# Triangle multiplication, triangle attention, transition and involution on a pair map

A Trainium2 kernel in raw Bass, and a series of changes to it. Each change is traced through the code, then its result is given.

The kernel runs two triangle products, two attention passes, a two-layer transition and a 25-tap involution on one 128-partition map, with one instruction stream per engine in a block. The tensor engine writes eight PSUM banks; the scalar and vector engines take the results to SBUF, GPSIMD scales the attention probabilities and applies the attention gates, and DMAs restack rows. Each attention loops over 16 tiles, with transposes 3 steps and value products 4 steps behind the scores. Hand-placed semaphores order the engines; `shared` maps both passes of a stage to one semaphore, and `at` adds the first pass's raises from `RAISES`, or 2 where it has no entry. Many buffers are views of one tensor, such as `hid`, `zr` and `zhi` on `og`, so a view's reuse relies on waits as well.

## The kernel

This version passes the check below. Parts that the changes do not touch are left out, as marked.

~~~python
from contextlib import ExitStack
import concourse.bass as bass
from concourse import mybir
ALU = mybir.AluOpType
ACT = mybir.ActivationFunctionType
F32 = mybir.dt.float32
F32R = mybir.dt.float32r
AX_X = mybir.AxisListType.X
N = 64
C = 32
GB = 128 // C
RB = N // GB
F = RB * N
HALF = F // 2
HB = RB // 2
H = 4
CH = C // 2
TAPS = 25
KS = 5
PAD = KS // 2
G8 = 8
PW = N + 2 * PAD
PH = RB + 2 * PAD
VEC = {}
# ... lines 25 to 34 left out
NVEC = VEC["b2"] + TAPS
TAW = 2 * 128 + GB * H + C
CONST = ("center", "mean", "ident", "bdscale", "pair")
def build_program(nc, z_rows, z_cols, vecs, consts, selrow, tm_w, tm_rows, ta_w, ta_qk, pt_w, inv_w1, inv_w2, out):
    with ExitStack() as ctx:
        def sb(name, cols, dt=F32, parts=128):
            return ctx.enter_context(nc.sbuf_tensor(name, [parts, cols], dt))
        signals = {}
        NORMS = ("tm0_ln", "tm0_lng", "tm0_lno", "tm1_ln", "tm1_lno", "ta0_ln", "ta1_ln", "pt_ln")
        RAISES = {"abproj": 8, "abtanh": 8, "ab": 8, "t": 4, "tB_act": 1, "tB_dve": 1, "bhi": 1, "braw": 32, "bias_hop": 16,
                  "yproj": 8, "y_act": 4, "y_dve": 4, "fill": 16, "fill_act": 16, "opened": 8, "xhi": 1, "xlo": 1, "xstacked": 16 * GB * 4}
        RAISES.update({k: 16 for k in ("scores", "max", "shifted", "exp", "sum", "rinv", "probs", "ptrans", "PT", "av", "avout", "og")})
        def shared(name):
            for norm in NORMS:
                if name == norm + "_xn":
                    return "ln_xn", 2 * [n for n in NORMS if n not in LN_BIAS_FOLDED].index(norm)
                if name.startswith(norm + "_"):
                    return "ln_" + name[len(norm) + 1:], 2 * NORMS.index(norm)
            for kind in ("tm", "ta"):
                if name[:2] == kind and name[2] in "01" and name[3] == "_":
                    return kind + name[3:], int(name[2]) * RAISES.get(name[4:], 2)
            return name, 0
        def sig(name):
            name = shared(name)[0]
            if name not in signals:
                signals[name] = ctx.enter_context(nc.semaphore(name))
            return signals[name]
        def at(name, count):
            return shared(name)[1] + count
        psum = ctx.enter_context(nc.psum_tensor("psum", [128, 8 * HALF], F32))
# ... lines 65 to 74 left out
        def V(name):
            return vec[:, VEC[name]:VEC[name] + 1]
        def K(name):
            i = CONST.index(name)
            return cst[:, 128 * i:128 * i + 128]
# ... lines 80 to 90 left out
        Y = sb("Y", H * F)
# ... lines 92 to 101 left out
        NE = 4
        soft = sb("soft", 8 * HALF)
        E_ = [soft[:, i * HALF:(i + 1) * HALF] for i in range(NE)]
        PN = [soft[:, i * HALF:(i + 1) * HALF] for i in (4, 5)]
        PT = [soft[:, i * HALF:(i + 1) * HALF] for i in (6, 7)]
# ... lines 107 to 127 left out
        perm = [vals[:, 0:F], vals[:, F:2 * F], gate]
        arrive = [vals[:, 2 * F:3 * F], vals[:, 3 * F:4 * F], z1T]
        qk = soft[0:32, 0:2 * 2 * H * 128]
        rowraw = gate[0:2, :]
        rowhi = th[0:2, :].bitcast(F32R)
        ivw2raw = gth[:, 0:TAPS * 128]
        w2hi = Y[:, 0:TAPS * 128].bitcast(F32R)
        hid = [og[:, i * HALF:(i + 1) * HALF] for i in range(8)]
        xpad = soft[:, 0:PH * PW]
        zr = og[:, 2 * F:3 * F]
        zhi = og[:, 3 * F:4 * F].bitcast(F32R)
        zst = sb("zst", F, F32R)
        NPROD, NSUM = 8, 4
        prod = [gth[:, i * F:(i + 1) * F] for i in range(4)] + [vals[:, i * F:(i + 1) * F] for i in range(4)]
        psums = [lnroom[:, i * F:(i + 1) * F] for i in range(NSUM)]
        res = Y[:, 0:F]
        hop = [nc.dram_tensor(f"hop{i}", (128, F), F32, kind="Internal").ap() for i in range(3)]
        bias_hop = [nc.dram_tensor(f"bias_hop{i}", (GB * H, F), F32, kind="Internal").ap() for i in range(2)]
        def half(buf, ch):
            return buf[:, ch * HALF:(ch + 1) * HALF]
        def raw_cols(ap):
            return ap.rearrange("p (n r g) -> p n g r", n=HB, g=GB)
        def sorted_cols(ap):
            return ap.rearrange("p (n g r) -> p n g r", n=HB, g=GB)
        xpad_v = xpad[:, :].rearrange("p (a b) -> p a b", b=PW)
        def window(ch, dr, dn):
            r0 = PAD + HB * ch + dr
            return xpad_v[:, r0:r0 + HB, PAD + dn:PAD + dn + N]
        def rows8(ap):
            return ap.rearrange("p (a b) -> p a b", b=N)
        TILES = 16
        LAG_P, LAG_A = 3, 4
        def tile_of(t):
            return t // 8, 2 * (t % 8)
        YBANKS = ((2, 3, 6, 7), (0, 1, 4, 5))
        FILL_STEPS = ((), (), (), ("v0", "g0"), ("v1", "g2"), ("v2",), ("v3", "g1"), ("v4", "g3"), ("v5",),
                      ("v6", "g4"), ("v7", "g6"), ("g5",), ("g7",))
        OUT_PARTS = {True: ((0, 2, 0, RB, 8), (2, GB, 0, HB, 12), (2, GB, HB, RB, TILES)),
                     False: ((0, 2, 0, HB, 4), (0, 2, HB, RB, 8), (2, GB, 0, HB, 12), (2, GB, HB, RB, TILES))}
        OUT_STEPS = {True: (16, 18, None), False: (16, 17, 18, None)}
        FILL = [k for step in FILL_STEPS for k in step]
        def filled(kind):
            return FILL.index(kind) + 1
        def opened(kind):
            return [k for k in FILL if k[0] == "g"].index(kind) + 1
        TAP_ORDER = sorted(range(TAPS), key=lambda p: (p % KS != PAD, p))
        HEAD_SINGLES, PAIRS = 1, 12
        SUMS = [(i,) for i in range(HEAD_SINGLES)]
        SUMS += [(HEAD_SINGLES + 2 * i, HEAD_SINGLES + 2 * i + 1) for i in range(PAIRS)]
        SUMS += [(i,) for i in range(HEAD_SINGLES + 2 * PAIRS, TAPS)]
        def term_of(tap):
            return [tap in taps for taps in SUMS].index(True)
        def kern_banks(i):
            return psum[:, (2 + 2 * (i % 3)) * HALF:(4 + 2 * (i % 3)) * HALF]
        WARM_START, WARM_LN, WARM_HOP, WARM_HEAD = 3, 5, 4, 2
        WARM_TAIL, WARM_END = (0, 0, 0, 0), 2
        WARM_STEP = [1 if t in (3, 4, 5) else 0 for t in range(TILES + LAG_P)]
        WARM_TRIANGLE = 2
        LN = {
            "tm0_ln": (z0R, x, 0, (0, 1), (2, 3), "tm0_lnin", "eps5"),
            "tm0_lng": (z0T, xg, 1, (0, 1), (2, 3), "tm0_lnin", "eps5"),
            "tm0_lno": (tB, y, 0, (6, 7), (4, 5), "tm0_lnout", "eps5x16"),
            "tm1_ln": (upd, x, 0, (0, 1), (2, 3), "tm1_lnin", "eps5"),
            "tm1_lno": (tB, y, 0, (0, 1), (4, 5), "tm1_lnout", "eps5x16"),
            "ta0_ln": (upd, x, 0, (0, 1), (2, 3), "ta0_ln", "eps5"),
            "ta1_ln": (z3T, x, 0, (0, 1), (2, 3), "ta1_ln", "eps5"),
            "pt_ln": (z4T, x, 0, (0, 1), (2, 3), "pt", "eps5"),
        }
        LN_OF_SUM = ("tm1_ln", "ta0_ln")
        LN_BIAS_FOLDED = ("tm0_lno", "tm1_lno", "pt_ln")
# ... lines 198 to 225 left out
            def attention(st, s):
                stack(st, (0,), (0, 1))
                sp.wait_ge(sig(f"{st}_brow"), at(f"{st}_brow", 2))
                sp.dma_start(bias_hop[s][:, :], brow).then_inc(sig(f"{st}_bias_hop"), 16)
                stack(st, (0,), (2, 3))
                sp.wait_ge(sig(f"{st}_bias_hop"), at(f"{st}_bias_hop", 16))
                for part in range(2):
                    sp.dma_start(braw[part * N:(part + 1) * N, :].rearrange("q (h k) -> q h k", h=H),
                                 bias_hop[s].rearrange("(h g) (r k) -> (g r) h k", h=H, k=N)).then_inc(sig(f"{st}_braw"), 16)
                stack(st, (1, 2, 3))
# ... lines 236 to 245 left out
        def _(pool):
# ... lines 247 to 253 left out
            def permute(i, name, src, ready):
                pool.wait_ge(sig(ready), at(ready, 2))
                pool.tensor_copy(perm[i][:, :].rearrange("p (g n r) -> p r g n", g=GB, n=RB),
                                 src[:, :].rearrange("p (r g n) -> p r g n", g=GB, n=RB)).then_inc(sig(f"{name}_permuted"), 1)
# ... lines 258 to 270 left out
            def attention(st):
                for t in range(TILES + LAG_A):
                    if t < TILES:
                        pool.wait_ge(sig(f"{st}_rinv"), at(f"{st}_rinv", t + 1))
                        if t >= 2:
                            pool.wait_ge(sig(f"{st}_ptrans"), at(f"{st}_ptrans", t - 1))
                        pool.tensor_tensor(
                            PN[t % 2][:, :].rearrange("p (a k) -> p a k", k=N),
                            E_[t % NE][:, :].rearrange("p (a k) -> p a k", k=N),
                            rinv[:, 8 * t:8 * t + 8].unsqueeze(2).broadcast_to([128, 8, N]), ALU.mult,
                        ).then_inc(sig(f"{st}_probs"), 1)
                    if t >= LAG_A:
                        u = t - LAG_A
                        gp, r = tile_of(u)
                        pos = slice(r * N, (r + 2) * N)
                        pair = slice(2 * gp, 2 * gp + 2)
                        pool.wait_ge(sig(f"{st}_opened"), at(f"{st}_opened", opened(f"g{2 * (2 * gp + 1) + r // HB}")))
                        pool.wait_ge(sig(f"{st}_avout"), at(f"{st}_avout", u + 1))
                        pool.tensor_tensor(
                            og[:, :].rearrange("p (g f) -> p g f", g=GB)[:, pair, pos],
                            gth[:, :].rearrange("p (g f) -> p g f", g=GB)[:, pair, pos],
                            avout[u % 2][:, :].rearrange("p (g f) -> p g f", g=2), ALU.mult).then_inc(sig(f"{st}_og"), 1)
            permute(2, "z2", z2R, "tm1_z")
            settle(2, "z2", z2T)
            attention("ta0")
            attention("ta1")
            pool.wait_ge(sig("ta1_probs"), at("ta1_probs", TILES))
            pool.memset(xpad[:, :], 0.0).then_inc(sig("xpad_zero"), 1)
            for i in range(PAIRS):
# ... lines 300 to 305 left out
        def _(act):
            def squares(name):
                src, dst, sset, cb, vb, w, eps = LN[name]
                for ch in range(2):
                    act.wait_ge(sig(f"{name}_centered"), at(f"{name}_centered", ch + 1))
                    nc.scalar.activation(half(sq[sset], ch), bank[cb[ch]][:, :], ACT.Square).then_inc(sig(f"{name}_sq"), 1)
            def log_variance(name, ch):
                src, dst, sset, cb, vb, w, eps = LN[name]
                act.wait_ge(sig(f"{name}_var"), at(f"{name}_var", ch + 1))
                nc.scalar.activation(half(logv[sset], ch), bank[vb[ch]][:, :], ACT.Ln, bias=V(eps)).then_inc(sig(f"{name}_logv"), 1)
            def inverse_deviation(name, ch):
                sset = LN[name][2]
                act.wait_ge(sig(f"{name}_logv"), at(f"{name}_logv", ch + 1))
                nc.scalar.activation(half(rstd[sset], ch), half(logv[sset], ch), ACT.Exp, scale=-0.5).then_inc(sig(f"{name}_rstd"), 1)
            def deviations(name):
                for ch in range(2):
                    log_variance(name, ch)
                    inverse_deviation(name, ch)
            def layer_norm(name, then_tanh=True):
                nc.scalar.preload_act_table_set("natural_log_exp_and_others")
                squares(name)
                deviations(name)
                if then_tanh:
                    nc.scalar.preload_act_table_set("exp_and_others")
# ... lines 330 to 346 left out
            def gate_tanh(st, s):
                for ch in range(2):
                    act.wait_ge(sig(f"{st}_gproj"), at(f"{st}_gproj", ch + 1))
                    act.wait_ge(sig("halfgb"), at("halfgb", 1))
                    nc.scalar.activation(half(th, ch), bank[(2, 0)[s] + ch], ACT.Tanh, bias=halfgb[:, s:s + 1],
                                         scale=0.5).then_inc(sig(f"{st}_gtanh"), 1)
# ... lines 353 to 358 left out
            def t_back(st):
                act.wait_ge(sig(f"{st}_ttr"), at(f"{st}_ttr", 1))
                nc.scalar.activation(sorted_cols(half(tB, 0)), raw_cols(bank[2][:, :]), ACT.Copy).then_inc(sig(f"{st}_tB_act"), 1)
# ... lines 362 to 379 left out
            def attention(st, s):
                layer_norm(f"{st}_ln")
                for ch in range(2):
                    act.wait_ge(sig(f"{st}_bproj"), at(f"{st}_bproj", ch + 1))
                    nc.scalar.activation(brow[:, ch * HALF:(ch + 1) * HALF], bank[4 + ch][0:16, :],
                                         ACT.Copy).then_inc(sig(f"{st}_brow"), 1)
                for ch in range(2):
                    for h in (0, 2):
                        act.wait_ge(sig(f"{st}_yproj"), at(f"{st}_yproj", 4 * ch + h + 1))
                        nc.scalar.activation(half(Y[:, h * F:(h + 1) * F], ch), bank[YBANKS[ch][h]],
                                             ACT.Copy).then_inc(sig(f"{st}_y_act"), 1)
                def fill(kind):
                    n = int(kind[1])
                    act.wait_ge(sig(f"{st}_fill"), at(f"{st}_fill", filled(kind)))
                    src = bank[6 + FILL.index(kind) % 2]
                    if kind[0] == "g":
                        op = nc.scalar.activation(gth[:, n * HALF:(n + 1) * HALF], src, ACT.Tanh,
                                                  bias=halfgb[:, 2 + s:3 + s], scale=0.5)
                    else:
                        op = nc.scalar.activation(vals[:, n * HALF:(n + 1) * HALF], src, ACT.Copy)
                    op.then_inc(sig(f"{st}_fill_act"), 1)
                def values_out(u):
                    act.wait_ge(sig(f"{st}_av"), at(f"{st}_av", u + 1))
                    if u >= 2:
                        act.wait_ge(sig(f"{st}_og"), at(f"{st}_og", u - 1))
                    nc.scalar.activation(
                        avout[u % 2][:, :].rearrange("p (g a q) -> p a g q", g=2, a=2),
                        psum[:, 4 * HALF:6 * HALF].rearrange("p (a f) -> p a f", a=2)[:, :, 0:128].rearrange("p a (g q) -> p a g q", g=2),
                        ACT.Copy).then_inc(sig(f"{st}_avout"), 1)
                def transposed_out(u):
                    act.wait_ge(sig(f"{st}_ptrans"), at(f"{st}_ptrans", u + 1))
                    if u >= 2:
                        act.wait_ge(sig(f"{st}_av"), at(f"{st}_av", u - 1))
                    nc.scalar.activation(PT[u % 2], bank[2 + u % 2], ACT.Copy).then_inc(sig(f"{st}_PT"), 1)
                for t in range(TILES + LAG_A):
                    if t < len(FILL_STEPS):
                        for kind in FILL_STEPS[t]:
                            fill(kind)
                    if LAG_P <= t < TILES + LAG_P:
                        transposed_out(t - LAG_P)
                    if t < TILES:
                        act.wait_ge(sig(f"{st}_shifted"), at(f"{st}_shifted", t + 1))
                        nc.scalar.activation(E_[t % NE], E_[t % NE], ACT.Exp).then_inc(sig(f"{st}_exp"), 1)
                    if t >= LAG_A:
                        values_out(t - LAG_A)
            attention("ta0", 0)
            attention("ta1", 1)
            layer_norm("pt_ln", False)
            act.wait_ge(sig("folded"), 1)
            for n in range(0, 8, 2):
                act.wait_ge(sig("pt_hproj"), at("pt_hproj", n + 1))
                nc.scalar.activation(hid[n], bank[4 + n % 4], ACT.Relu, bias=folded[:, 2:3]).then_inc(sig("pt_hact"), 1)
            act.wait_ge(sig("bn_ready"), at("bn_ready", 1))
# ... lines 433 to 440 left out
        def _(dve):
            def layer_norm(name):
                src, dst, sset, cb, vb, w, eps = LN[name]
                if name in LN_BIAS_FOLDED:
                    for ch in range(2):
                        dve.wait_ge(sig(f"{name}_rstd"), at(f"{name}_rstd", ch + 1))
                        nc.vector.scalar_tensor_tensor(half(dst, ch), bank[cb[ch]], V(w + "_w"), half(rstd[sset], ch),
                                                       ALU.mult, ALU.mult).then_inc(sig(f"{name}_x"), 1)
                    return
                for ch in range(2):
                    dve.wait_ge(sig(f"{name}_rstd"), at(f"{name}_rstd", ch + 1))
                    nc.vector.tensor_tensor(half(xn[sset], ch), bank[cb[ch]][:, :], half(rstd[sset], ch),
                                            ALU.mult).then_inc(sig(f"{name}_xn"), 1)
                    dve.wait_ge(sig(f"{name}_xn"), at(f"{name}_xn", ch + 1))
                    nc.vector.tensor_scalar(half(dst, ch), half(xn[sset], ch), V(w + "_w"), V(w + "_b"),
                                            ALU.mult, ALU.add).then_inc(sig(f"{name}_x"), 1)
            nc.vector.memset(sq[0][:, 0:256], 0.0).then_inc(sig("blank"), 1)
            dve.wait_ge(sig("in_vec"), at("in_vec", 16))
            nc.vector.tensor_scalar(halfgb[:, :], vec[:, VEC["tm0_gb"]:VEC["tm0_gb"] + 4], 0.5, None, ALU.mult).then_inc(sig("halfgb"), 1)
            dve.wait_ge(sig("in_rows"), at("in_rows", 32))
            nc.vector.tensor_copy(selr[:, :], selraw[:, :]).then_inc(sig("rows_ready"), 1)
            nc.vector.tensor_copy(rowhi[:, :], rowraw[:, :]).then_inc(sig("rows_hi"), 1)
            dve.wait_ge(sig("rows_hi"), at("rows_hi", 1))
            nc.vector.scalar_tensor_tensor(rows[:, :], rowhi.bitcast(F32), V("lo_row")[0:2, :], rowraw[:, :],
                                           ALU.mult, ALU.add).then_inc(sig("rows_ready"), 1)
            layer_norm("tm0_ln")
            dve.wait_ge(sig("in_const"), at("in_const", 16))
            nc.vector.tensor_copy(pairr[:, :], K("pair")).then_inc(sig("pair_ready"), 1)
            for s in range(2):
                dve.wait_ge(sig("qk_product"), at("qk_product", s + 1))
                nc.vector.tensor_tensor(wyh[:, s * 512:(s + 1) * 512].rearrange("p (h m) -> p h m", h=H),
                                        bank[6 + s][:, :].rearrange("p (h m) -> p h m", h=H),
                                        K("bdscale").unsqueeze(1).broadcast_to([128, H, 128]), ALU.mult).then_inc(sig("wyh_ready"), 1)
            def involution_weights():
                dve.wait_ge(sig("in_ivw2"), at("in_ivw2", 16))
                nc.vector.tensor_copy(w2hi, ivw2raw).then_inc(sig("w2_hi"), 1)
            def other_weights():
                dve.wait_ge(sig("w2_hi"), at("w2_hi", 1))
                nc.vector.scalar_tensor_tensor(w2s[:, :], w2hi.bitcast(F32), V("lo_w"), ivw2raw,
                                               ALU.mult, ALU.add).then_inc(sig("w2_ready"), 1)
            def attention_weights():
                dve.wait_ge(sig("in_taw"), at("in_taw", 16))
                for s in range(2):
                    nc.vector.tensor_scalar(wohalf[:, s * C:(s + 1) * C], taw[:, s * TAW + 272:s * TAW + 304], 0.5, None,
                                            ALU.mult).then_inc(sig("wo_ready"), 1)
                nc.vector.tensor_copy(wvghi.rearrange("p (s m) -> p s m", s=2),
                                      taw[:, :].rearrange("p (s m) -> p s m", s=2)[:, :, 0:256]).then_inc(sig("wvg_hi"), 1)
                dve.wait_ge(sig("wvg_hi"), at("wvg_hi", 1))
                nc.vector.scalar_tensor_tensor(wvg[:, :].rearrange("p (s m) -> p s m", s=2),
                                               wvghi.bitcast(F32).rearrange("p (s m) -> p s m", s=2), V("lo_q"),
                                               taw[:, :].rearrange("p (s m) -> p s m", s=2)[:, :, 0:256],
                                               ALU.mult, ALU.add).then_inc(sig("wvg_ready"), 1)
                dve.wait_ge(sig("bn_a"), at("bn_a", 1))
                nc.vector.tensor_tensor(bnscale[:, 2:3], bnscale[:, 1:2], V("bn_gamma"), ALU.mult).then_inc(sig("bn_b"), 1)
# ... lines 495 to 510 left out
            def tm_rest(st, s, g, zres, znew, others, weights):
# ... lines 512 to 521 left out
                if st == "tm0":
# ... lines 523 to 525 left out
                    for ch in range(2):
                        dve.wait_ge(sig("tm0_gtanh"), at("tm0_gtanh", ch + 1))
                        nc.vector.tensor_scalar(half(gate, ch), half(th, ch), 0.5, 0.5, ALU.mult, ALU.add).then_inc(sig("tm0_gate"), 1)
                    dve.wait_ge(sig("tm0_gate"), 2)
                dve.wait_ge(sig("folded"), 1)
# ... lines 531 to 534 left out
                for ch in range(2):
                    dve.wait_ge(sig(f"{st}_zo"), at(f"{st}_zo", ch + 1))
                    nc.vector.scalar_tensor_tensor(half(upd, ch), bank[6 + ch][:, :], folded[:, s:s + 1], half(g, ch),
                                                   ALU.add, ALU.mult).then_inc(sig(f"{st}_upd"), 1)
                for ch in range(2):
                    dve.wait_ge(sig(f"{st}_upd"), at(f"{st}_upd", ch + 1))
# ... lines 541 to 546 left out
            def attention(st, s, zres, znew, others, z_steps):
                layer_norm(f"{st}_ln")
                def residual(ch):
                    for name in others:
                        dve.wait_ge(sig(name), at(name, 1))
                    dve.wait_ge(sig(f"{st}_oproj"), at(f"{st}_oproj", ch + 1))
                    nc.vector.scalar_tensor_tensor(half(znew, ch), bank[6 + ch], V(f"{st}_ob"), half(zres, ch),
                                                   ALU.add, ALU.add).then_inc(sig(f"{st}_z"), 1)
                dve.wait_ge(sig(f"{st}_ln_x"), at(f"{st}_ln_x", 2))
                nc.vector.tensor_copy(xhi, x[:, :]).then_inc(sig(f"{st}_xhi"), 1)
                dve.wait_ge(sig(f"{st}_xhi"), at(f"{st}_xhi", 1))
                nc.vector.tensor_tensor(xlo, x[:, :], xhi.bitcast(F32), ALU.subtract).then_inc(sig(f"{st}_xlo"), 1)
                xb = xbd[:, :].rearrange("p (r a q) -> p r a q", a=2, q=N)
                for g2 in range(2):
                    nc.vector.tensor_scalar(xb[:, :, g2, :], rows8(x[:, :]), V(f"mask_g{g2}"), None,
                                            ALU.mult).then_inc(sig(f"{st}_xbd"), 1)
                for ch in range(2):
                    for h in (1, 3):
                        dve.wait_ge(sig(f"{st}_yproj"), at(f"{st}_yproj", 4 * ch + h + 1))
                        nc.vector.tensor_copy(half(Y[:, h * F:(h + 1) * F], ch), bank[YBANKS[ch][h]]).then_inc(sig(f"{st}_y_dve"), 1)
                dve.wait_ge(sig(f"{st}_braw"), at(f"{st}_braw", 32))
                nc.vector.tensor_copy(bhi[:, :], braw[:, :]).then_inc(sig(f"{st}_bhi"), 1)
                dve.wait_ge(sig(f"{st}_bhi"), at(f"{st}_bhi", 1))
                for again in range(2):
                    nc.vector.scalar_tensor_tensor(bst[:, :].rearrange("p (h a k) -> p h a k", h=H, a=2)[:, :, again, :],
                                                   bhi[:, :].bitcast(F32).rearrange("p (h k) -> p h k", h=H), V("lo_pair"),
                                                   braw[:, :].rearrange("p (h k) -> p h k", h=H), ALU.mult, ALU.add).then_inc(sig(f"{st}_bst"), 1)
                for t in range(TILES + LAG_A):
                    if t < TILES:
                        sc = bank[t % 2].rearrange("p (a k) -> p a k", k=N)
                        dve.wait_ge(sig(f"{st}_scores"), at(f"{st}_scores", t + 1))
                        nc.vector.tensor_reduce(mx[:, 8 * t:8 * t + 8], sc, AX_X, ALU.max).then_inc(sig(f"{st}_max"), 1)
                        dve.wait_ge(sig(f"{st}_max"), at(f"{st}_max", t + 1))
                        if t >= NE:
                            dve.wait_ge(sig(f"{st}_probs"), at(f"{st}_probs", t - NE + 1))
                        nc.vector.tensor_tensor(E_[t % NE].rearrange("p (a k) -> p a k", k=N), sc,
                                                mx[:, 8 * t:8 * t + 8].unsqueeze(2).broadcast_to([128, 8, N]),
                                                ALU.subtract).then_inc(sig(f"{st}_shifted"), 1)
                    if 1 <= t <= TILES:
                        u = t - 1
                        dve.wait_ge(sig(f"{st}_exp"), at(f"{st}_exp", u + 1))
                        nc.vector.tensor_reduce(rsum[:, 8 * u:8 * u + 8], E_[u % NE].rearrange("p (a k) -> p a k", k=N),
                                                AX_X, ALU.add).then_inc(sig(f"{st}_sum"), 1)
                        dve.wait_ge(sig(f"{st}_sum"), at(f"{st}_sum", u + 1))
                        nc.vector.reciprocal(rinv[:, 8 * u:8 * u + 8], rsum[:, 8 * u:8 * u + 8]).then_inc(sig(f"{st}_rinv"), 1)
                    for kind in FILL_STEPS[t - 1] if 1 <= t <= len(FILL_STEPS) else ():
                        if kind[0] == "g":
                            n = int(kind[1])
                            dve.wait_ge(sig(f"{st}_fill_act"), at(f"{st}_fill_act", filled(kind)))
                            nc.vector.tensor_scalar(gth[:, n * HALF:(n + 1) * HALF], gth[:, n * HALF:(n + 1) * HALF], 1.0, None,
                                                    ALU.add).then_inc(sig(f"{st}_opened"), 1)
                    for ch in range(2):
                        if t == z_steps[ch]:
                            residual(ch)
            attention_weights()
            attention("ta0", 0, z2T, z3T, ("z2_settled",), (TILES + LAG_A - 1, TILES + LAG_A - 1))
            attention("ta1", 1, z3T, z4T, (), (TILES + LAG_A - 1, TILES + LAG_A - 1))
            layer_norm("pt_ln")
            def relu(n):
                dve.wait_ge(sig("pt_hproj"), at("pt_hproj", n + 1))
                nc.vector.tensor_scalar(hid[n], bank[4 + n % 4], folded[:, 2:3], 0.0, ALU.add, ALU.max).then_inc(sig("pt_hdve"), 1)
            def padded_result(ch):
                dve.wait_ge(sig("xpad_zero"), at("xpad_zero", 1))
                dve.wait_ge(sig("pt_hused"), at("pt_hused", ch + 1))
                nc.vector.scalar_tensor_tensor(window(ch, 0, 0), rows8(bank[ch][:, :]), V("pt_b2"), rows8(half(z4T, ch)),
                                               ALU.add, ALU.add).then_inc(sig("pt_z"), 1)
            for n in (1, 3, 5):
                relu(n)
            padded_result(0)
            relu(7)
            padded_result(1)
            for ch in range(2):
                dve.wait_ge(sig("inv_zr"), at("inv_zr", ch + 1))
                nc.vector.tensor_copy(half(zhi, ch), half(zr, ch)).then_inc(sig("inv_zhi"), 1)
                dve.wait_ge(sig("inv_zhi"), at("inv_zhi", ch + 1))
                nc.vector.scalar_tensor_tensor(half(zst, ch), half(zhi, ch).bitcast(F32), V("lo_z"), half(zr, ch),
                                               ALU.mult, ALU.add).then_inc(sig("inv_zst"), 1)
            for i, p in enumerate(TAP_ORDER):
                if p % KS != PAD:
# ... lines 626 to 635 left out
                nc.vector.scalar_tensor_tensor(rows8(prod[i % NPROD]), rows8(kern_banks(i)),
                                               vec[:, VEC["b2"] + p:VEC["b2"] + p + 1],
                                               xpad_v[:, p % KS:p % KS + RB, p // KS:p // KS + N],
                                               ALU.add, ALU.mult).then_inc(sig("inv_prod"), 1)
        @block.tensor
        def _(pe):
            mm = nc.tensor.matmul
            def keep_warm(b, n, operand=cst):
                for _ in range(n):
                    mm(bank[b][:, 0:256], operand[:, 0:128], operand[:, 0:256], start=True, stop=True, skip_group_check=True)
            def centre(name, waits):
                src, dst, sset, cb, vb, w, eps = LN[name]
                for ch in range(2):
                    for who, count in waits[ch]:
                        pe.wait_ge(sig(who), at(who, count))
                    mm(bank[cb[ch]], K("center"), half(src, ch), start=name not in LN_OF_SUM, stop=True,
                       skip_group_check=True).then_inc(sig(f"{name}_centered"), 1)
            def centre_residual(name, residual):
                for ch in range(2):
                    mm(bank[LN[name][3][ch]], K("center"), half(residual, ch), start=True, stop=False, skip_group_check=True)
            def variance(name):
                src, dst, sset, cb, vb, w, eps = LN[name]
                for ch in range(2):
                    pe.wait_ge(sig(f"{name}_sq"), at(f"{name}_sq", ch + 1))
                    mm(bank[vb[ch]], K("mean"), half(sq[sset], ch), start=True, stop=True).then_inc(sig(f"{name}_var"), 1)
            def layer_norm(name, waits, warm=WARM_LN):
                centre(name, waits)
                variance(name)
                keep_warm(2 if name.endswith("lno") else 4, warm)
            pe.wait_ge(sig("blank"), at("blank", 1))
            keep_warm(4, WARM_START, sq[0])
            pe.wait_ge(sig("in_stats"), at("in_stats", 16))
            layer_norm("tm0_ln", ([("in_z0R_0", 16)], [("in_z0R_1", 16)]), 0)
            pe.wait_ge(sig("in_const"), at("in_const", 16))
            pe.wait_ge(sig("in_qk"), at("in_qk", 16))
            for s in range(2):
                for h in range(H):
                    q0 = s * 1024 + h * 128
                    last = mm(bank[6 + s][:, h * 128:(h + 1) * 128], qk[:, q0:q0 + 128], qk[:, q0 + 512:q0 + 640], start=True, stop=True)
                last.then_inc(sig("qk_product"), 1)
            def ab_projections(st, s, tiles):
                pe.wait_ge(sig("rows_ready"), at("rows_ready", 2))
# ... lines 678 to 688 left out
            def gate_projection(st, s, src, src_name, b0):
                for ch in range(2):
                    pe.wait_ge(sig(src_name), at(src_name, ch + 1))
                    mm(bank[b0 + ch], tmw[:, s * 768 + 512:s * 768 + 640], half(src, ch), start=True, stop=True).then_inc(sig(f"{st}_gproj"), 1)
            def triangle(st, lhs_kind):
                pe.wait_ge(sig(f"{st}_ab"), at(f"{st}_ab", 8))
                for c in range(C):
# ... lines 696 to 700 left out
                    if c % 8 == 7:
                        last.then_inc(sig(f"{st}_t"), 1)
            def triangle_back(st, s, in_gap=None):
                if st == "tm0":
                    pe.wait_ge(sig("tm0_lng_logv"), at("tm0_lng_logv", 2))
                keep_warm(2, WARM_TRIANGLE)
                pe.wait_ge(sig(f"{st}_tP_act"), at(f"{st}_tP_act", 2))
                pe.wait_ge(sig(f"{st}_tP_dve"), at(f"{st}_tP_dve", 2))
                for n in range(RB):
                    last = nc.tensor.transpose(bank[2 + n // HB][:, (n % HB) * N:(n % HB + 1) * N],
                                               tP[:, n * 128:(n + 1) * 128], K("ident")[0:64, 0:64])
                    if n % HB == HB - 1:
                        last.then_inc(sig(f"{st}_ttr"), 1)
                layer_norm(f"{st}_lno", ([(f"{st}_tB_act", 1)] + ([] if in_gap else [(f"{st}_gtanh", 2)]), [(f"{st}_tB_dve", 1)]),
                           1 if in_gap else WARM_LN)
                if in_gap:
                    in_gap()
                for ch in range(2):
                    pe.wait_ge(sig(f"{st}_lno_x"), at(f"{st}_lno_x", ch + 1))
                    mm(bank[6 + ch][:, :], tmw[:, s * 768 + 640:s * 768 + 768], half(y, ch), start=True, stop=True).then_inc(sig(f"{st}_zo"), 1)
            ab_projections("tm0", 0, range(0, 4))
            centre("tm0_lng", ([("in_z0T", 16), ("tm0_ln_x", 2)], []))
            ab_projections("tm0", 0, range(4, 8))
            variance("tm0_lng")
            triangle("tm0", 0)
            def in_gap():
                gate_projection("tm0", 0, xg, "tm0_lng_x", 2)
                pe.wait_ge(sig("in_ptw"), at("in_ptw", 16))
                for s in range(2):
                    mm(bank[0][:, s:s + 1], tmw[:, s * 768 + 640:s * 768 + 768], V(f"tm{s}_lnout_b"), start=True, stop=True,
                       skip_group_check=True)
                mm(bank[0][:, 2:3], ptw[0:C, 0:128], V("pt_b")[0:C, :], start=True, stop=True,
                   skip_group_check=True).then_inc(sig("bias_products"), 1)
# ... lines 734 to 743 left out
            def attention(st, s, swap, ln_waits):
                w0 = s * TAW
                layer_norm(f"{st}_ln", ln_waits)
                pe.wait_ge(sig("in_taw"), at("in_taw", 16))
                for ch in range(2):
# ... lines 749 to 756 left out
                def fill(kind):
# ... lines 758 to 768 left out
                    else:
                        last = mm(b, wvg[:, s * 256 + 128:s * 256 + 256], xstack[:, n * HALF:(n + 1) * HALF], start=True, stop=True)
                    last.then_inc(sig(f"{st}_fill"), 1)
                pe.wait_ge(sig(f"{st}_y_act"), at(f"{st}_y_act", 4))
                pe.wait_ge(sig(f"{st}_y_dve"), at(f"{st}_y_dve", 4))
# ... lines 774 to 799 left out
                for t in range(TILES + LAG_A):
                    if t < TILES:
# ... lines 802 to 806 left out
                        for i2 in range(2):
                            r = r0 + i2
                            last = mm(b.rearrange("p (h a k) -> p h a k", h=H, a=2)[:, :, i2, :],
                                      xbd[64 * gp:64 * gp + 64, r * 128:(r + 1) * 128],
                                      Y[64 * gp:64 * gp + 64, :].rearrange("p (h f) -> p h f", h=H)[:, :, r * N:(r + 1) * N],
                                      start=False, stop=True, skip_group_check=True)
                        last.then_inc(sig(f"{st}_scores"), 1)
                    if t < LAG_P:
                        keep_warm(4, WARM_HEAD)
# ... lines 816 to 818 left out
                    if LAG_P <= t < TILES + LAG_P:
# ... lines 820 to 824 left out
                        for k in range(4):
                            last = nc.tensor.transpose(bank[2 + u % 2][:, 128 * k:128 * k + 128],
                                                       PN[u % 2][:, 128 * k:128 * k + 128], K("ident"))
                        last.then_inc(sig(f"{st}_ptrans"), 1)
                    if t >= LAG_A:
                        u = t - LAG_A
                        gp, r0 = tile_of(u)
                        if t >= TILES:
                            pe.wait_ge(sig(f"{st}_shifted"), at(f"{st}_shifted", TILES))
                            keep_warm(0, WARM_TAIL[t - TILES])
                        pe.wait_ge(sig(f"{st}_PT"), at(f"{st}_PT", u + 1))
# ... lines 836 to 838 left out
                        for i2 in range(2):
                            for g2 in range(2):
                                for h in range(H):
# ... lines 842 to 844 left out
                                    last = mm(bank[4 + i2][C * h:C * h + C, o0:o0 + 64], vals[64 * i2:64 * i2 + 64, v0:v0 + C],
                                              PT[u % 2][64 * i2:64 * i2 + 64, p0:p0 + 64], start=True, stop=True, skip_group_check=True)
                        last.then_inc(sig(f"{st}_av"), 1)
                    out_projection(t)
                keep_warm(0, WARM_END)
# ... lines 850 to 854 left out
            def hidden(ns):
                for n in ns:
                    pe.wait_ge(sig("pt_ln_x"), at("pt_ln_x", n // 4 + 1))
                    if n >= 4:
                        pe.wait_ge(sig("pt_hdve" if n % 2 else "pt_hact"), (n - 4) // 2 + 1)
                    mm(bank[4 + n % 4], ptw[:, (n % 4) * 128:(n % 4 + 1) * 128], half(x, n // 4), start=True, stop=True,
                       ).then_inc(sig("pt_hproj"), 1)
            def second_layer(ch):
                pe.wait_ge(sig("pt_hact"), 2 * ch + 2)
                pe.wait_ge(sig("pt_hdve"), 2 * ch + 2)
                for g in range(GB):
                    last = mm(bank[ch][C * g:C * g + C, :], ptw[:, 512:512 + C], hid[4 * ch + g], start=True, stop=True,
                              skip_group_check=True)
                last.then_inc(sig("pt_hused"), 1)
            hidden((0, 1, 2, 3, 4))
            second_layer(0)
            hidden((5, 6, 7))
            keep_warm(3, 2)
            second_layer(1)
            keep_warm(4, 3)
            pe.wait_ge(sig("in_ivw1"), at("in_ivw1", 16))
            for ch in range(2):
                pe.wait_ge(sig("pt_z"), at("pt_z", ch + 1))
                mm(rows8(bank[2 + ch][:, :]), ivw1[:, :], window(ch, 0, 0), start=True, stop=True).then_inc(sig("inv_zproj"), 1)
            keep_warm(4, 5)
            pe.wait_ge(sig("w2_ready"), at("w2_ready", 1))
            pe.wait_ge(sig("inv_zst"), 2)
            pe.wait_ge(sig("inv_zr"), 2)
            LAG = 2
            kern = 0
            for j in range(len(SUMS) + LAG):
                while kern < TAPS and (j >= len(SUMS) or kern <= SUMS[j][-1]):
                    p = TAP_ORDER[kern]
                    if kern >= 3:
                        pe.wait_ge(sig("inv_prod"), kern - 2)
                    for ch in range(2):
                        last = mm(half(kern_banks(kern), ch), w2s[:, p * 128:(p + 1) * 128], half(zst, ch), start=True, stop=True)
                    last.then_inc(sig("inv_kern"), 1)
                    kern += 1
                if j < LAG:
                    continue
                taps = SUMS[j - LAG]
                if len(taps) == 2:
                    pe.wait_ge(sig("inv_sum"), j - LAG - HEAD_SINGLES + 1)
                    term = psums[(j - LAG - HEAD_SINGLES) % NSUM]
                else:
                    pe.wait_ge(sig("inv_prod"), taps[0] + 1)
                    term = prod[taps[0] % NPROD]
                for ch in range(2):
                    last = mm(bank[ch], K("ident"), half(term, ch), start=(j == LAG), stop=(j == len(SUMS) + LAG - 1))
                last.then_inc(sig("inv_acc"), 1)
def kernel(**inputs):
    import numpy as np
# ... lines 908 to 911 left out
    def blocked(m):
        return np.ascontiguousarray(m.reshape(GB, RB, N, C).transpose(0, 3, 1, 2).reshape(128, F))
    def diag(w):
        o = np.zeros((GB, C, GB, w.shape[1]), f4)
        for g in range(GB):
            o[g, :, g] = w
        return o.reshape(128, -1)
    def rep(v):
        return np.tile(v, (GB,) + (1,) * (v.ndim - 1))
    z = a["x"][0]
    vecs = np.zeros((128, NVEC), f4)
    def put(name, v):
        vecs[:, VEC[name]] = v
    def zparts(v):
        return np.tile(v, 128 // G8)
# ... lines 927 to 944 left out
    vecs[:, VEC["b2"]:VEC["b2"] + TAPS] = np.tile(a["inv_b2"].reshape(TAPS, G8).T, (128 // G8, 1))
# ... lines 946 to 952 left out
    for s in range(2):
        def columns(w):
            halves = [w[k][..., CH * ch:CH * ch + CH] for kinds in (("ap", "bp"), ("ag", "bg")) for ch in range(2) for k in kinds]
            return np.concatenate(halves, -1)
        tm_w.append(diag(columns({k: a[f"tm_{k}_w"][s] for k in ("ap", "bp", "ag", "bg")})))
        tm_w += [diag(a["tm_g_w"][s]), diag(a["tm_zo_w"][s])]
        row = np.tile(columns({k: a[f"tm_{k}_b"][s] for k in ("ap", "bp", "ag", "bg")}), GB)
        tm_rows.append(np.stack([row, row]))
    ta_w, ta_qk = [], []
    for s in range(2):
# ... lines 963 to 965 left out
        for k in ("ta_k_w", "ta_q_w"):
            w = a[k][s].reshape(C, H, C).transpose(2, 1, 0)
            ta_qk.append(np.tile(w[:, :, None, :], (1, 1, GB, 1)).reshape(C, H * 128))
# ... lines 969 to 984 left out
    for name, v in arrays.items():
        arrays[name] = np.ascontiguousarray(v)
        args.append(nc.dram_tensor(name, v.shape, F32, kind="ExternalInput").ap())
    args.append(nc.dram_tensor("result", (128, F), F32, kind="ExternalOutput").ap())
# ... lines 989 to 992 left out
~~~

## The check

Each version is built for the chip and then run in the instruction-level simulator with its race detector on. The run must end, and the outputs must be finite and agree with the reference within bounds. A version can fail by a data race (a PSUM bank conflict among them), a semaphore race, a deadlock, NaN or inf, wrong values, a read of memory that it has not written, or a refusal by the build. The simulator fills memory that was never written with NaN and refuses most reads of bytes that still belong to an earlier tile.

## Change 1, to the kernel above

~~~diff
--- before.py
+++ after.py
@@ -658,9 +658,11 @@
                 for ch in range(2):
                     pe.wait_ge(sig(f"{name}_sq"), at(f"{name}_sq", ch + 1))
                     mm(bank[vb[ch]], K("mean"), half(sq[sset], ch), start=True, stop=True).then_inc(sig(f"{name}_var"), 1)
-            def layer_norm(name, waits, warm=WARM_LN):
+            def layer_norm(name, waits, warm=None):
                 centre(name, waits)
                 variance(name)
+                if warm is None:
+                    warm = WARM_LN - 1 if name in LN_BIAS_FOLDED else WARM_LN
                 keep_warm(2 if name.endswith("lno") else 4, warm)
             pe.wait_ge(sig("blank"), at("blank", 1))
             keep_warm(4, WARM_START, sq[0])
~~~

The change makes the default `warm` of `layer_norm` on the tensor engine depend on the norm: `WARM_LN - 1` for names in `LN_BIAS_FOLDED`, `WARM_LN` otherwise. Two things are to be checked: whether every caller of `layer_norm` still hands `keep_warm` the bank and an integer count it needs, and whether no access to `bank[4]` or `bank[2]` depends for its ordering on the number of `keep_warm` matmuls.

`layer_norm` hands `warm` to `keep_warm(2 if name.endswith("lno") else 4, warm)`, where `range(n)` needs an integer. The `tm0_ln` call passes 0, and `triangle_back` passes `1 if in_gap else WARM_LN`, which is 1 or 5. A call without the argument, such as `layer_norm(f"{st}_ln", ln_waits)`, meets the new test: `ta0_ln` and `ta1_ln` get 5, and a folded name such as `pt_ln` gets 4. The bank expression is unchanged, so every caller supplies a bank and an integer.

A `keep_warm` matmul carries no wait and no `then_inc`. The signals sit on the matmuls of `centre` and `variance` before it and on later ones such as those in `hidden`, which write `bank[4]` with `start=True`. The Trainium skill's TensorE page states that matmuls start and complete in program order, so the tensor engine's writes of `bank[4]` and of `bank[2]`, which all use one row tile, keep their order for any count. The `lno` calls keep their explicit counts for `bank[2]`; a default call on a folded name drops one dummy write of `bank[4]`, and no semaphore count moves.

Verdict: it passes the check.

Result: the version passed the check.

## Change 2, on top of change 1

~~~diff
--- before.py
+++ after.py
@@ -43,7 +43,8 @@
         NORMS = ("tm0_ln", "tm0_lng", "tm0_lno", "tm1_ln", "tm1_lno", "ta0_ln", "ta1_ln", "pt_ln")
         RAISES = {"abproj": 8, "abtanh": 8, "ab": 8, "t": 4, "tB_act": 1, "tB_dve": 1, "bhi": 1, "braw": 32, "bias_hop": 16,
                   "yproj": 8, "y_act": 4, "y_dve": 4, "fill": 16, "fill_act": 16, "opened": 8, "xhi": 1, "xlo": 1, "xstacked": 16 * GB * 4}
-        RAISES.update({k: 16 for k in ("scores", "max", "shifted", "exp", "sum", "rinv", "probs", "ptrans", "PT", "av", "avout", "og")})
+        RAISES.update({k: 16 for k in ("scores", "max", "shifted", "exp", "sum", "rinv", "probs", "ptrans", "PT", "av", "og")})
+        RAISES["avout"] = 15
         def shared(name):
             for norm in NORMS:
                 if name == norm + "_xn":
@@ -182,7 +183,7 @@
         WARM_START, WARM_LN, WARM_HOP, WARM_HEAD = 3, 5, 4, 2
         WARM_TAIL, WARM_END = (0, 0, 0, 0), 2
         WARM_STEP = [1 if t in (3, 4, 5) else 0 for t in range(TILES + LAG_P)]
-        WARM_TRIANGLE = 2
+        WARM_TRIANGLE, WARM_KERNEL = 2, 4
         LN = {
             "tm0_ln": (z0R, x, 0, (0, 1), (2, 3), "tm0_lnin", "eps5"),
             "tm0_lng": (z0T, xg, 1, (0, 1), (2, 3), "tm0_lnin", "eps5"),
@@ -279,7 +280,7 @@
                             E_[t % NE][:, :].rearrange("p (a k) -> p a k", k=N),
                             rinv[:, 8 * t:8 * t + 8].unsqueeze(2).broadcast_to([128, 8, N]), ALU.mult,
                         ).then_inc(sig(f"{st}_probs"), 1)
-                    if t >= LAG_A:
+                    if LAG_A <= t < TILES + LAG_A - 1:
                         u = t - LAG_A
                         gp, r = tile_of(u)
                         pos = slice(r * N, (r + 2) * N)
@@ -420,7 +421,7 @@
                     if t < TILES:
                         act.wait_ge(sig(f"{st}_shifted"), at(f"{st}_shifted", t + 1))
                         nc.scalar.activation(E_[t % NE], E_[t % NE], ACT.Exp).then_inc(sig(f"{st}_exp"), 1)
-                    if t >= LAG_A:
+                    if LAG_A <= t < TILES + LAG_A - 1:
                         values_out(t - LAG_A)
             attention("ta0", 0)
             attention("ta1", 1)
@@ -595,6 +596,18 @@
                             dve.wait_ge(sig(f"{st}_fill_act"), at(f"{st}_fill_act", filled(kind)))
                             nc.vector.tensor_scalar(gth[:, n * HALF:(n + 1) * HALF], gth[:, n * HALF:(n + 1) * HALF], 1.0, None,
                                                     ALU.add).then_inc(sig(f"{st}_opened"), 1)
+                    if t == TILES + LAG_A - 1:
+                        u = TILES - 1
+                        gp, r = tile_of(u)
+                        pair = slice(2 * gp, 2 * gp + 2)
+                        dve.wait_ge(sig(f"{st}_av"), at(f"{st}_av", TILES))
+                        for i2 in range(2):
+                            pos = slice((r + i2) * N, (r + i2 + 1) * N)
+                            last = nc.vector.tensor_tensor(
+                                og[:, :].rearrange("p (g f) -> p g f", g=GB)[:, pair, pos],
+                                gth[:, :].rearrange("p (g f) -> p g f", g=GB)[:, pair, pos],
+                                bank[4 + i2][:, 0:128].rearrange("p (g f) -> p g f", g=2), ALU.mult)
+                        last.then_inc(sig(f"{st}_og"), 1)
                     for ch in range(2):
                         if t == z_steps[ch]:
                             residual(ch)
@@ -610,10 +623,11 @@
                 dve.wait_ge(sig("pt_hused"), at("pt_hused", ch + 1))
                 nc.vector.scalar_tensor_tensor(window(ch, 0, 0), rows8(bank[ch][:, :]), V("pt_b2"), rows8(half(z4T, ch)),
                                                ALU.add, ALU.add).then_inc(sig("pt_z"), 1)
-            for n in (1, 3, 5):
+            for n in (1, 3):
                 relu(n)
             padded_result(0)
-            relu(7)
+            for n in (5, 7):
+                relu(n)
             padded_result(1)
             for ch in range(2):
                 dve.wait_ge(sig("inv_zr"), at("inv_zr", ch + 1))
@@ -714,7 +728,7 @@
                     if n % HB == HB - 1:
                         last.then_inc(sig(f"{st}_ttr"), 1)
                 layer_norm(f"{st}_lno", ([(f"{st}_tB_act", 1)] + ([] if in_gap else [(f"{st}_gtanh", 2)]), [(f"{st}_tB_dve", 1)]),
-                           1 if in_gap else WARM_LN)
+                           1 if in_gap else None)
                 if in_gap:
                     in_gap()
                 for ch in range(2):
@@ -871,16 +885,14 @@
             hidden((0, 1, 2, 3, 4))
             second_layer(0)
             hidden((5, 6, 7))
-            keep_warm(3, 2)
-            second_layer(1)
-            keep_warm(4, 3)
             pe.wait_ge(sig("in_ivw1"), at("in_ivw1", 16))
             for ch in range(2):
+                if ch == 1:
+                    second_layer(1)
                 pe.wait_ge(sig("pt_z"), at("pt_z", ch + 1))
                 mm(rows8(bank[2 + ch][:, :]), ivw1[:, :], window(ch, 0, 0), start=True, stop=True).then_inc(sig("inv_zproj"), 1)
-            keep_warm(4, 5)
+            keep_warm(4, WARM_KERNEL)
             pe.wait_ge(sig("w2_ready"), at("w2_ready", 1))
-            pe.wait_ge(sig("inv_zst"), 2)
             pe.wait_ge(sig("inv_zr"), 2)
             LAG = 2
             kern = 0
@@ -890,6 +902,7 @@
                     if kern >= 3:
                         pe.wait_ge(sig("inv_prod"), kern - 2)
                     for ch in range(2):
+                        pe.wait_ge(sig("inv_zst"), ch + 1)
                         last = mm(half(kern_banks(kern), ch), w2s[:, p * 128:(p + 1) * 128], half(zst, ch), start=True, stop=True)
                     last.then_inc(sig("inv_kern"), 1)
                     kern += 1
~~~

The change moves each attention's last gating product to the vector engine, reading PSUM, moves `second_layer(1)` between the `inv_zproj` matmuls, and waits on `inv_zst` per half. Two things are to be checked: whether `second_layer(1)` has read `hid[4]` to `hid[7]` before `zr` and `zhi` overwrite those columns of `og`, and whether the `og` and `avout` counts match what their waiters expect.

`hid[4]` is `og[:, 2048:2560]`. `zr` is `og[:, 2 * F:3 * F]` with `F` 1024, so `half(zr, 0)` covers the same columns, which `second_layer(1)` reads as `hid[4 * ch + g]`. `zhi` lies on `hid[6]` and `hid[7]`, but the vector engine writes it behind `padded_result(1)`, which waits for `pt_hused` at 2, raised by the last matmul of `second_layer(1)`. `half(zr, 1)` needs the second projection, issued after those reads.

`half(zr, 0)` is formed from the first projection, in `bank[2]`, which raises `inv_zproj` to 1. That matmul now stands ahead of `second_layer(1)`, whose matmuls still wait for `pt_hdve` at 4. The count shows that the projection finished and says nothing of a later matmul, so the write of `half(zr, 0)` and the read of `hid[4]` are unordered.

The counts agree: `og` gets 15 raises from GPSIMD and one from the vector engine, and `avout` gets 15 for waits of at most 15. The write to `og` races with the read in `second_layer(1)`.

Verdict: it fails with a data race.

Result: the version failed with a data race.

~~~text
RaceCondition: Single-core race (core 0)
WRITE(og) without proper synchronization with prior op READ(og) which is PE instruction #1126, but this WRITE is only synchronized with PE instructions through #1125.
Prior Instruction I-3145 :  PE Matmult wait:S[pt_hdve]>=4 out=[dt.float32@psum_set+512:[[4096, 32], [1, 512]]] in=[dt.float32@og_set+2048:[[4096, 128], [1, 512]], dt.float32@ptw_set+512:[[544, 128], [1, 32]]] start_tensor_calc=True stop_tensor_calc=True tile_size=(128, 32) tile_position=(0, 0) 
Current Instruction I-901 : ACT Activation wait:S[inv_zproj]>=1 out=[dt.float32@og_set+2048:[[4096, 128], [1, 512]]] in=[dt.float32@psum_set+1024:[[4096, 128], [1, 512]], dt.float32@bnscale_set+3:[[4, 128], [1, 1]], dt.float32@bnscale_set+2:[[4, 128], [1, 1]], 0] func=ActivationFunctionType.Relu  update:S[inv_zr]++1
~~~

## Change 3, on top of change 1

~~~diff
--- before.py
+++ after.py
@@ -182,7 +182,7 @@
         WARM_START, WARM_LN, WARM_HOP, WARM_HEAD = 3, 5, 4, 2
         WARM_TAIL, WARM_END = (0, 0, 0, 0), 2
         WARM_STEP = [1 if t in (3, 4, 5) else 0 for t in range(TILES + LAG_P)]
-        WARM_TRIANGLE = 2
+        WARM_TRIANGLE, WARM_KERNEL = 2, 6
         LN = {
             "tm0_ln": (z0R, x, 0, (0, 1), (2, 3), "tm0_lnin", "eps5"),
             "tm0_lng": (z0T, xg, 1, (0, 1), (2, 3), "tm0_lnin", "eps5"),
@@ -610,10 +610,11 @@
                 dve.wait_ge(sig("pt_hused"), at("pt_hused", ch + 1))
                 nc.vector.scalar_tensor_tensor(window(ch, 0, 0), rows8(bank[ch][:, :]), V("pt_b2"), rows8(half(z4T, ch)),
                                                ALU.add, ALU.add).then_inc(sig("pt_z"), 1)
-            for n in (1, 3, 5):
+            for n in (1, 3):
                 relu(n)
             padded_result(0)
-            relu(7)
+            for n in (5, 7):
+                relu(n)
             padded_result(1)
             for ch in range(2):
                 dve.wait_ge(sig("inv_zr"), at("inv_zr", ch + 1))
@@ -714,7 +715,7 @@
                     if n % HB == HB - 1:
                         last.then_inc(sig(f"{st}_ttr"), 1)
                 layer_norm(f"{st}_lno", ([(f"{st}_tB_act", 1)] + ([] if in_gap else [(f"{st}_gtanh", 2)]), [(f"{st}_tB_dve", 1)]),
-                           1 if in_gap else WARM_LN)
+                           1 if in_gap else None)
                 if in_gap:
                     in_gap()
                 for ch in range(2):
@@ -873,14 +874,12 @@
             hidden((5, 6, 7))
             keep_warm(3, 2)
             second_layer(1)
-            keep_warm(4, 3)
             pe.wait_ge(sig("in_ivw1"), at("in_ivw1", 16))
             for ch in range(2):
                 pe.wait_ge(sig("pt_z"), at("pt_z", ch + 1))
                 mm(rows8(bank[2 + ch][:, :]), ivw1[:, :], window(ch, 0, 0), start=True, stop=True).then_inc(sig("inv_zproj"), 1)
-            keep_warm(4, 5)
+            keep_warm(4, WARM_KERNEL)
             pe.wait_ge(sig("w2_ready"), at("w2_ready", 1))
-            pe.wait_ge(sig("inv_zst"), 2)
             pe.wait_ge(sig("inv_zr"), 2)
             LAG = 2
             kern = 0
@@ -890,6 +889,7 @@
                     if kern >= 3:
                         pe.wait_ge(sig("inv_prod"), kern - 2)
                     for ch in range(2):
+                        pe.wait_ge(sig("inv_zst"), ch + 1)
                         last = mm(half(kern_banks(kern), ch), w2s[:, p * 128:(p + 1) * 128], half(zst, ch), start=True, stop=True)
                     last.then_inc(sig("inv_kern"), 1)
                     kern += 1
~~~

The change runs `padded_result(0)` before `relu(5)`, alters the `keep_warm` counts, and moves the `inv_zst` wait into the kernel loop, one half at a time. Two things are to be checked: whether each matmul on `half(zst, ch)` follows the write of that half, and whether the new vector order and the tensor engine's waits on `pt_hdve`, `pt_hused` and `pt_z` can all be met.

The vector engine writes `half(zst, 0)` and then `half(zst, 1)`, each with `.then_inc(sig("inv_zst"), 1)`, so count 1 stands for half 0 and count 2 for both. In the kernel loop `pe.wait_ge(sig("inv_zst"), ch + 1)` stands directly before the matmul on `half(zst, ch)`: 1 before half 0, 2 before half 1. Each read follows its write. Those writes need `inv_zr` and `inv_zhi` and no kernel matmul, so the waits end.

`padded_result(0)` needs `pt_hused` at 1 from `second_layer(0)`, which waits for `pt_hdve` at 2; `relu(1)` and `relu(3)` still come first. `hidden` for 5 and 7 waits for `pt_hdve` at 1 and 2, so `relu(5)` and `relu(7)` get their inputs. They bring `pt_hdve` to 4, which `second_layer(1)` awaits; its `pt_hused` 2 releases `padded_result(1)`, and `pt_z` reaches 2 for the second projection. Nothing earlier awaits something later. `keep_warm(4, WARM_KERNEL)` writes `bank[4]` after `second_layer(1)` waited for `pt_hact` at 4, past the scalar reads of that bank.

Verdict: it passes the check.

Result: the version passed the check.

## Change 4, on top of change 3

~~~diff
--- before.py
+++ after.py
@@ -43,7 +43,8 @@
         NORMS = ("tm0_ln", "tm0_lng", "tm0_lno", "tm1_ln", "tm1_lno", "ta0_ln", "ta1_ln", "pt_ln")
         RAISES = {"abproj": 8, "abtanh": 8, "ab": 8, "t": 4, "tB_act": 1, "tB_dve": 1, "bhi": 1, "braw": 32, "bias_hop": 16,
                   "yproj": 8, "y_act": 4, "y_dve": 4, "fill": 16, "fill_act": 16, "opened": 8, "xhi": 1, "xlo": 1, "xstacked": 16 * GB * 4}
-        RAISES.update({k: 16 for k in ("scores", "max", "shifted", "exp", "sum", "rinv", "probs", "ptrans", "PT", "av", "avout", "og")})
+        RAISES.update({k: 16 for k in ("scores", "max", "shifted", "exp", "sum", "rinv", "probs", "ptrans", "PT", "av", "og")})
+        RAISES["avout"] = 15
         def shared(name):
             for norm in NORMS:
                 if name == norm + "_xn":
@@ -182,7 +183,7 @@
         WARM_START, WARM_LN, WARM_HOP, WARM_HEAD = 3, 5, 4, 2
         WARM_TAIL, WARM_END = (0, 0, 0, 0), 2
         WARM_STEP = [1 if t in (3, 4, 5) else 0 for t in range(TILES + LAG_P)]
-        WARM_TRIANGLE, WARM_KERNEL = 2, 6
+        WARM_TRIANGLE, WARM_KERNEL = 2, 4
         LN = {
             "tm0_ln": (z0R, x, 0, (0, 1), (2, 3), "tm0_lnin", "eps5"),
             "tm0_lng": (z0T, xg, 1, (0, 1), (2, 3), "tm0_lnin", "eps5"),
@@ -279,7 +280,7 @@
                             E_[t % NE][:, :].rearrange("p (a k) -> p a k", k=N),
                             rinv[:, 8 * t:8 * t + 8].unsqueeze(2).broadcast_to([128, 8, N]), ALU.mult,
                         ).then_inc(sig(f"{st}_probs"), 1)
-                    if t >= LAG_A:
+                    if LAG_A <= t < TILES + LAG_A - 1:
                         u = t - LAG_A
                         gp, r = tile_of(u)
                         pos = slice(r * N, (r + 2) * N)
@@ -872,10 +873,10 @@
             hidden((0, 1, 2, 3, 4))
             second_layer(0)
             hidden((5, 6, 7))
-            keep_warm(3, 2)
-            second_layer(1)
             pe.wait_ge(sig("in_ivw1"), at("in_ivw1", 16))
             for ch in range(2):
+                if ch == 1:
+                    second_layer(1)
                 pe.wait_ge(sig("pt_z"), at("pt_z", ch + 1))
                 mm(rows8(bank[2 + ch][:, :]), ivw1[:, :], window(ch, 0, 0), start=True, stop=True).then_inc(sig("inv_zproj"), 1)
             keep_warm(4, WARM_KERNEL)
~~~

The change sets `avout` to 15 raises per attention, ends the GPSIMD gating one tile earlier, and moves `second_layer(1)` between the two `inv_zproj` matmuls. Two things are to be checked: whether `avout` and `og` are raised as often in each attention as `RAISES` and their waiters assume, and whether `hid[4]` to `hid[7]` are read before `zr` and `zhi` overwrite them.

`values_out` is unchanged and raises `avout` 16 times per attention, while `RAISES["avout"]` becomes 15. The GPSIMD product now runs under `if LAG_A <= t < TILES + LAG_A - 1:`, for `u` from 0 to 14, so it raises `og` 15 times. `OUT_PARTS` ends in `(2, GB, HB, RB, TILES)`: groups 2 and 3, rows 8 to 15, due at product 16.

In `ta0` the tensor engine's projection of that part waits for `og` at 16, which stands at 15. So `oproj` misses raises, and the vector engine stops in `residual` at `t` 19, which waits for them. Its `ta1` program lies behind that, so `rinv` stays at 16. GPSIMD, already in `attention("ta1")`, waits for `rinv` at 17 ahead of any further `og` raise. The circle is closed.

Two more faults lie past this stop. The `avout` offset lets GPSIMD read a tile early in `ta1`, and `second_layer(1)` now follows the projection behind `half(zr, 0)`, which shares columns with `hid[4]`. The deadlock is met first.

Verdict: it deadlocks.

Result: the version deadlocked.

~~~text
DeadlockException: Deadlock detected!
simulate(): machine quiescent with 20 timeline(s) still parked — deadlock:
  core 0 I-107: parked on SemWait { wait: SyncWait { sync_type: semaphore, id: 116, ant_name: Some("ta_xhi"), wait_mode: sem_ge_imm, wait_value: Some(2), wait_reg: None }, receive_overhead_ns: 0 }
  core 0 I-1282: parked on SemWait { wait: SyncWait { sync_type: semaphore, id: 205, ant_name: Some("ta_oproj"), wait_mode: sem_ge_imm, wait_value: Some(1), wait_reg: None }, receive_overhead_ns: 7 }
  core 0 I-1284: parked on DeviceAcquire { device: Engine { engine: DVE, component: WAIT_STAGE }, role: OTHER, parts: DeviceParts { mask: 65535, mode: 0 } }
[cut]
~~~

## Change 5, on top of change 3

~~~diff
--- before.py
+++ after.py
@@ -715,7 +715,7 @@
                     if n % HB == HB - 1:
                         last.then_inc(sig(f"{st}_ttr"), 1)
                 layer_norm(f"{st}_lno", ([(f"{st}_tB_act", 1)] + ([] if in_gap else [(f"{st}_gtanh", 2)]), [(f"{st}_tB_dve", 1)]),
-                           1 if in_gap else None)
+                           1 if in_gap else WARM_LN)
                 if in_gap:
                     in_gap()
                 for ch in range(2):
@@ -878,8 +878,9 @@
             for ch in range(2):
                 pe.wait_ge(sig("pt_z"), at("pt_z", ch + 1))
                 mm(rows8(bank[2 + ch][:, :]), ivw1[:, :], window(ch, 0, 0), start=True, stop=True).then_inc(sig("inv_zproj"), 1)
-            keep_warm(4, WARM_KERNEL)
+            keep_warm(4, 5)
             pe.wait_ge(sig("w2_ready"), at("w2_ready", 1))
+            pe.wait_ge(sig("inv_zst"), 2)
             pe.wait_ge(sig("inv_zr"), 2)
             LAG = 2
             kern = 0
@@ -889,7 +890,6 @@
                     if kern >= 3:
                         pe.wait_ge(sig("inv_prod"), kern - 2)
                     for ch in range(2):
-                        pe.wait_ge(sig("inv_zst"), ch + 1)
                         last = mm(half(kern_banks(kern), ch), w2s[:, p * 128:(p + 1) * 128], half(zst, ch), start=True, stop=True)
                     last.then_inc(sig("inv_kern"), 1)
                     kern += 1
~~~

The change restores one wait for `inv_zst` at 2 ahead of the kernel loop in place of the per-half waits, and restores the earlier `keep_warm` counts there and in `triangle_back`. Two things are to be checked: whether both halves of `zst` are written before any kernel matmul reads them, and whether the `keep_warm` writes to `bank[4]` fall where no other engine still uses that bank.

The vector engine writes `half(zst, 0)` and `half(zst, 1)`, one raise of `inv_zst` each, so the count reaches 2 only when both are written. `pe.wait_ge(sig("inv_zst"), 2)` stands in the tensor engine's stream before `kern = 0`, ahead of every matmul that reads `zst`. The writes wait for `inv_zr` and `inv_zhi`, and the projections behind `inv_zr` come earlier in the tensor stream, so this wait is met without any kernel matmul.

`bank[4]` last held the results of `hidden` for 0 and 4, both read by the scalar engine's Relu and counted by `pt_hact`. `second_layer(1)` waits for `pt_hact` at 4 before `keep_warm(4, 5)` is issued, so those reads are over. The next writer is `kern_banks(1)`, on the same engine with `start=True`. In `triangle_back` the name ends in `lno`, so the bank is 2: the scalar engine's read of it in `t_back` raises `tB_act`, which `centre` awaited before these matmuls. Five dummy writes instead of four add no wait and no raise.

Verdict: it passes the check.

Result: the version passed the check.

## Change 6, on top of change 3

~~~diff
--- before.py
+++ after.py
@@ -182,7 +182,7 @@
         WARM_START, WARM_LN, WARM_HOP, WARM_HEAD = 3, 5, 4, 2
         WARM_TAIL, WARM_END = (0, 0, 0, 0), 2
         WARM_STEP = [1 if t in (3, 4, 5) else 0 for t in range(TILES + LAG_P)]
-        WARM_TRIANGLE, WARM_KERNEL = 2, 6
+        WARM_TRIANGLE, WARM_KERNEL = 2, 4
         LN = {
             "tm0_ln": (z0R, x, 0, (0, 1), (2, 3), "tm0_lnin", "eps5"),
             "tm0_lng": (z0T, xg, 1, (0, 1), (2, 3), "tm0_lnin", "eps5"),
@@ -872,10 +872,10 @@
             hidden((0, 1, 2, 3, 4))
             second_layer(0)
             hidden((5, 6, 7))
-            keep_warm(3, 2)
-            second_layer(1)
             pe.wait_ge(sig("in_ivw1"), at("in_ivw1", 16))
             for ch in range(2):
+                if ch == 1:
+                    second_layer(1)
                 pe.wait_ge(sig("pt_z"), at("pt_z", ch + 1))
                 mm(rows8(bank[2 + ch][:, :]), ivw1[:, :], window(ch, 0, 0), start=True, stop=True).then_inc(sig("inv_zproj"), 1)
             keep_warm(4, WARM_KERNEL)
~~~

The change moves `second_layer(1)` between the two `inv_zproj` matmuls, drops `keep_warm(3, 2)`, and lowers `WARM_KERNEL` to 4. Two things are to be checked: whether the waits among `pt_z`, `pt_hused`, `pt_hact` and `pt_hdve` can all be met in the new order, and whether `second_layer(1)` has read `hid[4]` to `hid[7]` before `zr` and `zhi` are written over the same columns of `og`.

The vector order is `relu(1)`, `relu(3)`, `padded_result(0)`, `relu(5)`, `relu(7)`, `padded_result(1)`. `second_layer(0)` needs `pt_hact` and `pt_hdve` at 2 and raises `pt_hused` to 1; then `pt_z` reaches 1 and the first projection runs. `second_layer(1)` waits for both at 4, which `hid[6]` and `relu(7)` bring without that projection. Its `pt_hused` 2 gives `pt_z` 2 for the second projection. All waits are met.

`zr` starts at column `2 * F`, 2048 of `og`, where `hid[4]` starts too, so `half(zr, 0)` is the buffer that the first matmul of `second_layer(1)` reads. In the version it starts from, both projections followed that read. Now the first one, the source of `half(zr, 0)`, raises `inv_zproj` to 1 ahead of it. Its completion says nothing of a matmul issued later, and that matmul may still wait for `relu(7)`. `zhi` is safe, being written behind `padded_result(1)`, and `half(zr, 1)` is behind the second projection. For `half(zr, 0)` the write to `og` races with the read.

Verdict: it fails with a data race.

Result: the version failed with a data race.

~~~text
RaceCondition: Single-core race (core 0)
WRITE(og) without proper synchronization with prior op READ(og) which is PE instruction #1126, but this WRITE is only synchronized with PE instructions through #1125.
Prior Instruction I-3151 :  PE Matmult wait:S[pt_hdve]>=4 out=[dt.float32@psum_set+512:[[4096, 32], [1, 512]]] in=[dt.float32@og_set+2048:[[4096, 128], [1, 512]], dt.float32@ptw_set+512:[[544, 128], [1, 32]]] start_tensor_calc=True stop_tensor_calc=True tile_size=(128, 32) tile_position=(0, 0) 
Current Instruction I-913 : ACT Activation wait:S[inv_zproj]>=1 out=[dt.float32@og_set+2048:[[4096, 128], [1, 512]]] in=[dt.float32@psum_set+1024:[[4096, 128], [1, 512]], dt.float32@bnscale_set+3:[[4, 128], [1, 1]], dt.float32@bnscale_set+2:[[4, 128], [1, 1]], 0] func=ActivationFunctionType.Relu  update:S[inv_zr]++1
~~~

## Change 7, on top of change 3

~~~diff
--- before.py
+++ after.py
@@ -134,8 +134,8 @@
         w2hi = Y[:, 0:TAPS * 128].bitcast(F32R)
         hid = [og[:, i * HALF:(i + 1) * HALF] for i in range(8)]
         xpad = soft[:, 0:PH * PW]
-        zr = og[:, 2 * F:3 * F]
-        zhi = og[:, 3 * F:4 * F].bitcast(F32R)
+        zr = x
+        zhi = gateR[:, :].bitcast(F32R)
         zst = sb("zst", F, F32R)
         NPROD, NSUM = 8, 4
         prod = [gth[:, i * F:(i + 1) * F] for i in range(4)] + [vals[:, i * F:(i + 1) * F] for i in range(4)]
@@ -182,7 +182,7 @@
         WARM_START, WARM_LN, WARM_HOP, WARM_HEAD = 3, 5, 4, 2
         WARM_TAIL, WARM_END = (0, 0, 0, 0), 2
         WARM_STEP = [1 if t in (3, 4, 5) else 0 for t in range(TILES + LAG_P)]
-        WARM_TRIANGLE, WARM_KERNEL = 2, 6
+        WARM_TRIANGLE, WARM_KERNEL = 2, 4
         LN = {
             "tm0_ln": (z0R, x, 0, (0, 1), (2, 3), "tm0_lnin", "eps5"),
             "tm0_lng": (z0T, xg, 1, (0, 1), (2, 3), "tm0_lnin", "eps5"),
@@ -872,10 +872,10 @@
             hidden((0, 1, 2, 3, 4))
             second_layer(0)
             hidden((5, 6, 7))
-            keep_warm(3, 2)
-            second_layer(1)
             pe.wait_ge(sig("in_ivw1"), at("in_ivw1", 16))
             for ch in range(2):
+                if ch == 1:
+                    second_layer(1)
                 pe.wait_ge(sig("pt_z"), at("pt_z", ch + 1))
                 mm(rows8(bank[2 + ch][:, :]), ivw1[:, :], window(ch, 0, 0), start=True, stop=True).then_inc(sig("inv_zproj"), 1)
             keep_warm(4, WARM_KERNEL)
@@ -889,7 +889,6 @@
                     if kern >= 3:
                         pe.wait_ge(sig("inv_prod"), kern - 2)
                     for ch in range(2):
-                        pe.wait_ge(sig("inv_zst"), ch + 1)
                         last = mm(half(kern_banks(kern), ch), w2s[:, p * 128:(p + 1) * 128], half(zst, ch), start=True, stop=True)
                     last.then_inc(sig("inv_kern"), 1)
                     kern += 1
~~~

The change moves `zr` to `x` and `zhi` to `gateR`, places `second_layer(1)` between the two `inv_zproj` matmuls, and removes the `inv_zst` wait from the kernel loop. Two things are to be checked: whether `x` and `gateR` have no pending reader or writer when `zr` and `zhi` are written, and whether the remaining waits order the kernel matmuls after the vector engine's writes of `zst`.

`hidden` reads `x` up to `n` 7 before the first projection in the tensor stream, and `zr` is made from a projection, so those reads end first. `zhi` is written by the vector engine behind `padded_result(1)`, which waits for `pt_hused` at 2 and `xpad_zero`, so the transition's matmuls through `second_layer(1)` are over by then. `og` no longer carries `zr`.

The vector engine makes `zst` in two steps per half: it waits for `inv_zr`, copies `half(zr, ch)` to `half(zhi, ch)`, waits for `inv_zhi`, then writes `half(zst, ch)` and raises `inv_zst`. Ahead of the kernel loop the tensor engine waits for `w2_ready`, which counts the write of `w2s`, and for `inv_zr` at 2, which counts `zr`. Both `zr` counts are inputs to those steps, so neither shows that they ran. For `kern` 0 the test `if kern >= 3:` skips the `inv_prod` wait. The first matmul can therefore read `half(zst, 0)` while the vector engine has yet to write it: a race on `zst`, harmful on a chip too.

Verdict: it fails with a data race.

Result: the version failed with a data race.

~~~text
RaceCondition: Single-core race (core 0)
READ(zst) without proper synchronization with prior op WRITE(zst) which is DVE instruction #302, but this READ is only synchronized with DVE instructions through #300.
Prior Instruction I-1500 : DVE TensorScalarPtr wait:S[inv_zhi]>=1 out=[dt.float32r@zst_set:[[1024, 128], [1, 512]]] in=[dt.float32@gateR_set:[[1024, 128], [1, 512]], dt.float32@vec_set+34:[[64, 128], [1, 1]], dt.float32@x_set:[[1024, 128], [1, 512]]] op0=AluOpType.mult reverse0=False op1=AluOpType.add reverse1=False apply_transpose=False is_tensor_scalar_addr=False is_scalar_tensor_tensor=True is_tensor_tensor_scan=False negate_second_output=False  update:S[inv_zst]++1
[cut]
~~~
